# A change to a kernel

A Trainium2 kernel in raw Bass. Each change is traced through the code before it is run; then its result is given, and at the end why.

## The inputs

From the reference program:

~~~python
kernel_name = 'mk_flamingo_gated_d1_seqx_r4_070a16'
~~~

The reference program's inputs, by name, type and shape:

~~~text
x: float32 [16, 112, 256]
ctx_1024: float32 [16, 375, 256]
mask_BxS2_if0: int32 [16, 375]
g_xattn: float32 [1]
g_ffn: float32 [1]
L0_xattn_Wq: float32 [256, 256]
L0_xattn_Wk: float32 [256, 256]
L0_xattn_Wv: float32 [256, 256]
L0_xattn_Wo: float32 [256, 256]
L0_xattn_bo: float32 [256]
L0_ffn_ln_w: float32 [256]
L0_ffn_ln_b: float32 [256]
L0_ffn_router_w: float32 [256, 8]
L0_ffn_gate_w: float32 [8, 256, 512]
L0_ffn_up_w: float32 [8, 256, 512]
L0_ffn_down_w: float32 [8, 512, 256]
L0_ffn_sh_gate: float32 [256, 512]
L0_ffn_sh_up: float32 [256, 512]
L0_ffn_sh_down: float32 [512, 256]
~~~

## The kernel

This version passes the check below. Parts that the changes do not touch are left out, as marked.

~~~python
from contextlib import ExitStack
import concourse.bass as bass
from concourse import mybir
F32 = mybir.dt.float32
F32R = mybir.dt.float32r
BF16 = mybir.dt.bfloat16
I32 = mybir.dt.int32
U32 = mybir.dt.uint32
ALU = mybir.AluOpType
ACT = mybir.ActivationFunctionType
AX = mybir.AxisListType
B, S, D = 16, 112, 256
NK = 375
H, HD = 16, 16
E, FF = 8, 512
EPS = 1e-5
P = 128
T = B * S
KC = D // P
FC = FF // P
KEY_CHUNKS = [(0, 128), (128, 128), (256, NK - 256)]
HH = H // 2
PARTS = 3
ROUNDED_PAIRS = [(0, 0), (0, 1), (1, 0)]
K_PARTS = [0, 1, 2, 0, 1, 0]
Q_PARTS = [0, 0, 0, 1, 1, 2]
NPAIR = len(K_PARTS)
ROWS = NPAIR * HD
SHIFT_ROWS = 2
STACK = ROWS + SHIFT_ROWS
VW = HD + 1
HQ = HH * S
NB = 4 * S // 32
G, GB = 4, 4
GT = GB * S
TILES = (T + E * (P - 1)) // P
SLOTS = 3
assert TILES % SLOTS == 0
XROW = D + 1
NOBODY = 1 << 20
def build(nc, x, ctx, g_xattn, g_ffn, Wq, Wk, Wv, Wo, bo, ln_w, ln_b, router_w, gate_w, up_w, down_w,
          sh_gate, sh_up, sh_down, out):
    stack = ExitStack()
    with stack:
        def sem(name):
            return stack.enter_context(nc.semaphore(name))
        def sb(name, shape, dt=F32, scope=stack):
            return scope.enter_context(nc.sbuf_tensor(name, shape, dt))
        def bank(name, n=1):
            return stack.enter_context(nc.psum_tensor(name, [P, n * 512], F32))
        def need(eng, s, count):
            if not (isinstance(count, int) and count <= 0):
                eng.wait_ge(s, count)
        k_dram = nc.dram_tensor("k_parts_dram", [B, 2, PARTS, HD, HH, NK], BF16).ap()
        q_dram = nc.dram_tensor("q_parts_dram", [2, NPAIR, HD, HH, T], BF16).ap()
        xs_dram = nc.dram_tensor("sorted_rows_dram", [TILES * P, XROW], F32).ap()
        resid_dram = nc.dram_tensor("resid_dram", [T, D], F32).ap()
# ... lines 58 to 76 left out
        negmax = sb("negmax", [S, H])
        mparts = sb("mparts", [S, H, SHIFT_ROWS], BF16)
        lower = sb("lower", [S, S])
        ones = sb("ones", [S, P])
        iota_e = sb("iota_e", [S, E])
        iota_t = sb("iota_t", [P, TILES])
        start_t = sb("start_t", [P, TILES])
        raw = ExitStack()
        wraw = sb("wraw", [P, 4, KC, D], scope=raw)
        woX = sb("woX", [P, KC, 4, 4, 2, HD], scope=raw)
        qr = [sb(f"qr{p}", [P, GT], scope=raw) for p in range(2)]
        raw.close()
        raw2 = ExitStack()
        sg_raw = sb("sg_raw", [P, KC, FF], scope=raw2)
        su_raw = sb("su_raw", [P, KC, FF], scope=raw2)
        rw_raw = sb("rw_raw", [P, KC, E], scope=raw2)
        raw2.close()
        sg_lo = sb("sg_lo", [P, KC, FF], F32R)
        su_lo = sb("su_lo", [P, KC, FF], F32R)
        rw_lo = sb("rw_lo", [P, KC, E], F32R)
        xn2 = sb("xn2", [S, GB, D])
        xf0 = sb("xf0", [S, GB, D])
        s1 = ExitStack()
        cin = [sb(f"cin{p}", [P, 3, D], scope=s1) for p in range(2)]
        ctxT = [sb(f"ctxT{p}", [P, 2, KC, NK + 1], F32R, scope=s1) for p in range(2)]
        kp = sb("kp", [P, 2, PARTS, NK], BF16, scope=s1)
        kr = sb("kr", [P, 2, NK], scope=s1)
        vst = [sb(f"vst{p}", [P, 3, H, VW], scope=s1) for p in range(2)]
        wkT = sb("wkT", [P, 2, KC, D], F32R, scope=s1)
        wvT = sb("wvT", [P, 2, KC, D], F32R, scope=s1)
        zrow = sb("zrow", [P, XROW], scope=s1)
        kst = [sb(f"kst{p}", [STACK, H * NK + 16], BF16, scope=s1) for p in range(2)]
        qst = [sb(f"qst{p}", [STACK, H * S], BF16, scope=s1) for p in range(2)]
        s0 = ExitStack()
        wqT = sb("wqT", [P, KC, D], scope=s0)
        xn = sb("xn", [S, GB, D], scope=s0)
        xnT = [sb(f"xnT{p}", [P, KC, GT], scope=s0) for p in range(2)]
        qp = [[sb(f"qp{p}{o}", [P, PARTS, GT], BF16, scope=s0) for o in range(2)] for p in range(2)]
        s0.close()
        pT = [sb(f"pT{hh}", [P, 3, HQ], scope=s1) for hh in range(2)]
        turned = sb("turned", [P, NB, 32], scope=s1)
        rec = sb("rec", [P, NB], scope=s1)
        scaled = sb("scaled", [P, NB, 32], scope=s1)
        att = sb("att", [P, 4 * S], scope=s1)
        s1.close()
        s2 = ExitStack()
        eg = sb("eg", [P, E, KC, FF], scope=s2)
        xe = sb("xe", [S, B, XROW], scope=s2)
        s3 = ExitStack()
        xf = [xf0, sb("xf1", [S, GB, D], scope=s3)]
        passed = sb("passed", [P, TILES * E], scope=s3)
        before = sb("before", [S, B + 1, E], scope=s3)
        rank = sb("rank", [S, B, E], scope=s3)
        sg_hi = sb("sg_hi", [P, KC, FF], F32R, scope=s3)
        su_hi = sb("su_hi", [P, KC, FF], F32R, scope=s3)
        rw_hi = sb("rw_hi", [P, KC, E], F32R, scope=s3)
        sg, su, rw = (sg_hi, sg_lo), (su_hi, su_lo), (rw_hi, rw_lo)
        xfT = [sb(f"xfT{p}", [P, 2, KC, GT], F32R, scope=s3) for p in range(2)]
        silu = [sb(f"silu{p}", [P, GT], scope=s3) for p in range(2)]
        hT = sb("hT", [P, FC, GT], scope=s3)
        lgT = sb("lgT", [E, GT], scope=s3)
        s3.close()
        tg_round = [sb(f"tg_round{p}", [P, KC * FF], F32R, scope=s2) for p in range(SLOTS)]
        tg_rest = sb("tg_rest", [P, KC * FF], F32R, scope=s2)
        tu = sb("tu", [P, 2, KC * FF], F32R, scope=s2)
        td = sb("td", [P, 2, FC * D], F32R, scope=s2)
        gact = sb("gact", [P, FF], scope=s2)
        hrow = sb("hrow", [P, FF], scope=s2)
        xsT = sb("xsT", [P, 2, KC * P], F32R, scope=s2)
        hrT = sb("hrT", [P, 2, FC * P], F32R, scope=s2)
        lg = sb("lg", [S, GB, E], scope=s2)
        top = sb("top", [S, GB], scope=s2)
        score = sb("score", [S, GB], scope=s2)
        eq = sb("eq", [S, GB, E], scope=s2)
        pick = sb("pick", [S, GB], scope=s2)
        hot = sb("hot", [S, B, E], scope=s2)
        tot = sb("tot", [P, E], scope=s2)
        tot_i = sb("tot_i", [P, E], I32, scope=s2)
        ntile = sb("ntile", [P, E], scope=s2)
        upto = sb("upto", [P, E], scope=s2)
        first_row = sb("first_row", [P, E], scope=s2)
        texp = sb("texp", [P, TILES], scope=s2)
        texp_i = sb("texp_i", [P, TILES], I32, scope=s2)
        pos = sb("pos", [S, B], scope=s2)
        pos_i = sb("pos_i", [S, B], U32, scope=s2)
        xs = [sb(f"xs{p}", [P, XROW], scope=s2) for p in range(SLOTS)]
        who = [sb(f"who{p}", [P, 1], U32, scope=s2) for p in range(SLOTS)]
        resid = [sb(f"resid{p}", [P, D], scope=s2) for p in range(SLOTS)]
        s2.close()
        pair = bank("pair", 2)
        single = [bank(f"single{n}") for n in range(2, 8)]
        b0, b1 = pair[:, 0:512], pair[:, 512:1024]
        b2, b3, b4, b5, b6, b7 = (s[:, :] for s in single)
        ident_z, ident_ok, identb_ok = sem("ident_z"), sem("ident_ok"), sem("identb_ok")
        fill_ok = sem("fill_ok")
        wk_in, wv_in = sem("wk_in"), sem("wv_in")
        w2_in = sem("w2_in")
        x_in, small_in, sh_in = sem("x_in"), sem("small_in"), sem("sh_in")
        exp_in = sem("exp_in")
        zero_out = sem("zero_out")
        ones_v, pad_ok, turn_base = sem("ones_v"), sem("pad_ok"), sem("turn_base")
        wox_ok = sem("wox_ok")
        wT_done, wT_ok, wlo_ok = sem("wT_done"), sem("wT_ok"), sem("wlo_ok")
        woT_done, woT_ok = sem("woT_done"), sem("woT_ok")
        st_ok = sem("st_ok")
        lnv = sem("lnv")
        rs_ok = sem("rs_ok")
        xn_ok, xt_done = sem("xn_ok"), sem("xt_done")
        xt_a, xt_v = sem("xt_a"), sem("xt_v")
        qmm, q1_ok, qr_ok, q2_ok, q3_ok = sem("qmm"), sem("q1_ok"), sem("qr_ok"), sem("q2_ok"), sem("q3_ok")
        q_out = [[sem(f"q_out{p}{o}") for o in range(2)] for p in range(2)]
        tanh_ok, tb_ok, xb_ok = sem("tanh_ok"), sem("tb_ok"), sem("xb_ok")
        cin_in = [sem(f"cin_in{p}") for p in range(2)]
        ct_done = sem("ct_done")
        ct_hi, ct_lo = sem("ct_hi"), sem("ct_lo")
        kmm, vmm = sem("kmm"), sem("vmm")
        k1_ok, kr_ok, k2_ok, k3_ok = sem("k1_ok"), sem("kr_ok"), sem("k2_ok"), sem("k3_ok")
        v_a, v_v = sem("v_a"), sem("v_v")
        k_out = [sem(f"k_out{o}") for o in range(2)]
        k_in = [[sem(f"k_in{p}{hh}") for hh in range(2)] for p in range(2)]
        ones_k = sem("ones_k")
        smax, red = sem("smax"), sem("red")
        mp1, mp_ok = sem("mp1"), sem("mp_ok")
        mt_done, mt_ok = sem("mt_done"), sem("mt_ok")
        sc_done, exp_ok, pv_done = sem("sc_done"), sem("exp_ok"), sem("pv_done")
        turned_ok, rec_ok, scaled_ok, att_ok = sem("turned_ok"), sem("rec_ok"), sem("scaled_ok"), sem("att_ok")
        wo_done, x2_ok = sem("wo_done"), sem("x2_ok")
        const_ok, s2_init, s2_fill = sem("const_ok"), sem("s2_init"), sem("s2_fill")
        xn2_ok, xf_ok, xfb_ok = sem("xn2_ok"), sem("xf_ok"), sem("xfb_ok")
        xn2_scaled, base_ok = sem("xn2_scaled"), sem("base_ok")
        sw_hi, sw_lo = sem("sw_hi"), sem("sw_lo")
        xft_done, xft_hi, xft_lo = sem("xft_done"), sem("xft_hi"), sem("xft_lo")
        lgT_done, lgT_ok, lg_done = sem("lgT_done"), sem("lgT_ok"), sem("lg_done")
        rt = sem("rt")
        tanh_top, score_ok, xe_ok = sem("tanh_top"), sem("score_ok"), sem("xe_ok")
        g_done, u_done, silu_ok, h_ok = sem("g_done"), sem("u_done"), sem("silu_ok"), sem("h_ok")
        dn_done, y_ok, resid_out = sem("dn_done"), sem("y_ok"), sem("resid_out")
        rank_done, rk = sem("rank_done"), sem("rk")
        scat = sem("scat")
        xs_in = [sem(f"xs_in{p}") for p in range(SLOTS)]
        who_ok = sem("who_ok")
        resid_in = [sem(f"resid_in{p}") for p in range(SLOTS)]
        xst_done, xst_hi, xst_lo = sem("xst_done"), sem("xst_hi"), sem("xst_lo")
        tg_hi, tg_lo, tu_hi, tu_lo = sem("tg_hi"), sem("tg_lo"), sem("tu_hi"), sem("tu_lo")
        td_hi, td_lo = sem("td_hi"), sem("td_lo")
        gt_done, ut_done, gact_ok, hrow_ok = sem("gt_done"), sem("ut_done"), sem("gact_ok"), sem("hrow_ok")
        ht_done, hrt_hi, hrt_lo = sem("ht_done"), sem("hrt_hi"), sem("hrt_lo")
        dt_done, orow_ok = sem("dt_done"), sem("orow_ok")
        out_done = [sem(f"out_done{p}") for p in range(SLOTS)]
        ROUTER_STEPS = 6 + GB
        RANK_STEPS = 19
        def stats(ve, first, cols=slice(0, B)):
            me, mo = st[:, cols, 1], st[:, cols, 4]
            ve_, vo = st[:, cols, 2], st[:, cols, 5]
            nc.vector.tensor_tensor(mean[:, cols], me, mo, ALU.add).then_inc(lnv, 1)
            nc.vector.tensor_tensor(tmp[:, cols], me, mo, ALU.subtract).then_inc(lnv, 1)
            nc.vector.tensor_tensor(var[:, cols], ve_, vo, ALU.add).then_inc(lnv, 1)
            ve.wait_ge(lnv, first + 3)
            nc.vector.tensor_scalar(mean[:, cols], mean[:, cols], 0.5, None, ALU.mult).then_inc(lnv, 1)
            nc.vector.tensor_tensor(tmp[:, cols], tmp[:, cols], tmp[:, cols], ALU.mult).then_inc(lnv, 1)
            nc.vector.tensor_scalar(var[:, cols], var[:, cols], 1.0 / D, None, ALU.mult).then_inc(lnv, 1)
            ve.wait_ge(lnv, first + 6)
            nc.vector.scalar_tensor_tensor(out=var[:, cols], in0=tmp[:, cols], scalar=0.25, in1=var[:, cols],
                                           op0=ALU.mult, op1=ALU.add).then_inc(lnv, 1)
        STATS_STEPS = 7
        block = stack.enter_context(nc.Block())
        def g_lead(g):
            return 0 if g + 2 == G else 1
        def exists(b):
            return not isinstance(b, int) or b < B
        @block.sync
        def _(sp):
            def load_ctx(b, p):
                src = ctx[bass.ds(b, 1)]
                sp.dma_start(cin[p][:, 0:2, :], src[:, 0:256, :].rearrange("a (c p) d -> p (a c) d", p=P))\
                    .then_inc(cin_in[p], 16)
                sp.dma_start(cin[p][0:NK - 256, 2, :], src[:, 256:NK, :].rearrange("a p d -> (a p) d"))\
                    .then_inc(cin_in[p], 16)
            def load_ctx_after(b, p):
                sp.wait_ge(ct_done, 2 * b - 2)
                load_ctx(b, p)
            def weight(dst, w):
                return sp.dma_start(dst, w.rearrange("(k p) d -> p k d", p=P))
# ... lines 260 to 270 left out
            def store_keys(b, o):
                sp.wait_ge(k3_ok, 2 * b + o + 1)
                sp.dma_start(k_dram[bass.ds(b, 1), o].rearrange("a t d e k -> (d e) (a t) k"), kp[:, o, :, :])\
                    .then_inc(k_out[o], 16)
# ... lines 275 to 286 left out
            def store_queries(g):
                for o in range(2):
                    sp.wait_ge(q3_ok, 2 * g + o + 1)
                    row = 0
                    for part, n in enumerate((3, 2, 1)):
                        sp.dma_start(q_dram[o, row:row + n, :, :, g * GT:(g + 1) * GT].rearrange("t d e q -> (d e) t q"),
                                     qp[g % 2][o][:, part:part + 1, :].broadcast_to([P, n, GT])).then_inc(q_out[g % 2][o], 16)
                        row += n
# ... lines 295 to 311 left out
            def batch(b, p):
                if exists(b + 2):
                    store_keys(b + 2, 0)
                    store_keys(b + 2, 1)
                    load_stack(b + 2, p, 0)
                    load_stack(b + 2, p, 1)
                if exists(b + 4):
                    load_ctx_after(b + 4, p)
            def expert(e):
                for dst, w in ((eu, up_w), (ed, down_w)):
                    sp.dma_start(dst[:, bass.ds(e, 1), :, :],
                                 w[bass.ds(e, 1)].rearrange("e (k p) f -> p e k f", p=P)).then_inc(exp_in, 16)
# ... lines 324 to 344 left out
            def load_rows(t, p):
                need(sp, xst_done, t - 2)
                need(sp, who_ok, t - 2)
                sp.dma_start(xs[p][:, :], xs_dram[bass.ds(t * P, P), :]).then_inc(xs_in[p], 16)
# ... lines 349 to 355 left out
        def _(pe):
            def tr(out_, in_, n):
                return nc.tensor.transpose(out_, in_, ident[0:n, 0:n])
            pe.wait_ge(ident_ok, 1)
            def turn_weight(n, out_bank):
                for k in range(KC):
                    for o in range(KC):
                        mm = tr(out_bank[:, k * D + o * P:k * D + (o + 1) * P], wraw[:, n, o, k * P:(k + 1) * P], P)
                mm.then_inc(wT_done, 1)
            pe.wait_ge(wk_in, 16)
            turn_weight(0, b0)
            def turn_ctx(b, p, i, k):
                if k == 0:
                    pe.wait_ge(cin_in[p], 32 * i + 32)
                need(pe, (v_a, v_v)[k], b - 1)
                for c, (k0, n) in enumerate(KEY_CHUNKS):
                    mm = tr((b4, b5)[k][:, k0:k0 + n], cin[p][0:n, c, k * P:(k + 1) * P], n)
                mm.then_inc(ct_done, 1)
# ... lines 374 to 414 left out
            def turn_x(g):
                pe.wait_ge(xn_ok, GB * (g + 1))
                for k in range(KC):
                    need(pe, (xt_a, xt_v)[k], g)
                    for i in range(GB):
                        mm = tr((b6, b7)[k][:, i * S:(i + 1) * S], xn[:, i, k * P:(k + 1) * P], S)
                    mm.then_inc(xt_done, 1)
            def project_q(g, o):
                pe.wait_ge(xt_a, g + 1)
                pe.wait_ge(xt_v, g + 1)
                need(pe, qr_ok, 2 * g - 3 + o)
                for k in range(KC):
                    mm = nc.tensor.matmul((b0, b1, b2, b3)[2 * (g % 2) + o][:, 0:GT], wqT[:, k, o * P:(o + 1) * P],
                                          xnT[g % 2][:, k, :], start=(k == 0), stop=(k == KC - 1))
                mm.then_inc(qmm, 1)
# ... lines 430 to 438 left out
            def max_scores(b, p, heads):
                for h in heads:
                    if h % HH == 0:
                        pe.wait_ge(k_in[p][h // HH], 32 * (b - p) + 64)
                    need(pe, red, 16 * b + h - 1)
                    nc.tensor.matmul((b2, b3)[h % 2][0:S, 0:NK], qst[p][0:ROWS, h * S:(h + 1) * S],
                                     kst[p][0:ROWS, h * NK:(h + 1) * NK], start=True, stop=True).then_inc(smax, 1)
# ... lines 446 to 466 left out
            def values(b, p, hh):
                pe.wait_ge(exp_ok, 6 * b + 3 * hh + 3)
                if isinstance(b, int) and b == 0:
                    pe.wait_ge(turn_base, 1)
                if hh == 0:
# ... lines 472 to 482 left out
            def output(b, turns):
                pe.wait_ge(att_ok, b + 1)
                pe.wait_ge(mt_ok, turns)
                for g in range(4):
                    mm = nc.tensor.matmul(b7[0:S, 0:D], att[:, g * S:(g + 1) * S], woT[:, g, :],
                                          start=(g == 0), stop=(g == 3))
                mm.then_inc(wo_done, 1)
            def batch(b, p, i, first=False):
                nxt = exists(b + 1)
                keys = 2 * b + 5 if exists(b + 2) else 2 * B - 1
                def maxima(*heads):
                    if nxt:
                        max_scores(b + 1, 1 - p, heads)
                scores(b, p, 0, 0)
                maxima(0, 1)
                turn_max(b, p, 1)
                if not first:
                    values(b - 1, 1 - p, 1)
                maxima(2, 3)
# ... lines 502 to 517 left out
                maxima(10, 11)
                if not first:
                    output(b - 1, 2 * b + 3 if nxt else 2 * B)
                maxima(12, 13)
# ... lines 522 to 538 left out
            turn_max(0, 0, 0)
            batch(0, 0, 0, first=True)
            batch(1, 1, 0)
            with pe.Fori(1, B // 2 - 2) as i:
# ... lines 543 to 563 left out
            def turn_logits(g):
                pe.wait_ge(lgT_ok, g + 1)
                for i in range(GB):
                    mm = tr(b2[0:S, GT + i * E:GT + (i + 1) * E], lgT[:, i * S:(i + 1) * S], E)
                mm.then_inc(lg_done, 1)
# ... lines 569 to 577 left out
            def down(g, j):
                need(pe, y_ok, 2 * g - 1 + j)
                if g == 0 and j == 0:
                    pe.wait_ge(x2_ok, B)
                for i in range(2):
                    for f in range(FC):
                        if j == 0 and i == 0:
                            pe.wait_ge(h_ok, FC * g + f + 1)
                        at = (2 * j + i) * S
                        mm = nc.tensor.matmul((b7, b0)[j][0:S, i * D:(i + 1) * D], hT[:, f, at:at + S], sd[:, f, :],
                                              start=(f == 0), stop=(f == FC - 1))
                mm.then_inc(dn_done, 1)
            def ranks():
                pe.wait_ge(rt, ROUTER_STEPS * G)
# ... lines 592 to 622 left out
            TERMS = [(0, 0), (1, 0), (0, 1)]
            def turn_rows(t, p, i):
                pe.wait_ge(xs_in[p], 16 * i + 16)
                need(pe, xst_lo, t)
                for k in range(KC):
                    mm = tr(b0[:, k * P:(k + 1) * P], xs[p][:, k * P:(k + 1) * P], P)
                mm.then_inc(xst_done, 1)
# ... lines 630 to 653 left out
            def turn_hidden(t):
                pe.wait_ge(hrow_ok, t + 1)
                need(pe, hrt_lo, t)
                for f in range(FC):
                    mm = tr(b1[:, f * P:(f + 1) * P], hrow[:, f * P:(f + 1) * P], P)
                mm.then_inc(ht_done, 1)
# ... lines 660 to 672 left out
            def tile(t, p, i):
                gate(t, p)
                turn_hidden(t - 1)
                up(t)
                if not (isinstance(t, int) and t + 1 == TILES):
                    turn_rows(t + 1, (p + 1) % SLOTS, i + (p + 1) // SLOTS)
                tile_down(t - 1)
# ... lines 680 to 694 left out
        def _(act):
            def copy(o, i_, scale=1.0):
                return nc.scalar.activation(o, i_, ACT.Copy, scale=scale)
            def by_dim(w, src):
                return (w.rearrange("p k (o d e) -> p (k o) d e", o=2, d=HD),
                        src[:, 0:KC * D].rearrange("p (ko e d) -> p ko d e", e=HH, d=HD))
            def put_weight(n, w, src):
                act.wait_ge(wT_done, n + 1)
                for ko in range(4):
                    o_, i_ = by_dim(w, src)
                    mm = copy(o_[:, ko], i_[:, ko], scale=HD ** -0.5 if n == 2 else 1.0)
                mm.then_inc(wT_ok, 1)
            put_weight(0, wkT[:, 0], b0)
            def round_ctx(b, p, k):
                act.wait_ge(ct_done, 2 * b + k + 1)
                need(act, vmm, 2 * b - 2)
                copy(ctxT[p][:, 0, k, 0:NK], (b4, b5)[k][:, 0:NK]).then_inc(ct_hi, 1)
            def first_part(b, o):
                act.wait_ge(kmm, 2 * b + o + 1)
                need(act, k_out[o], 16 * b)
                copy(kp[:, o, 0, :], (b4, b5)[o][:, 0:NK]).then_inc(k1_ok, 1)
            def second_part(b, o):
                act.wait_ge(kr_ok, 2 * b + o + 1)
                copy(kp[:, o, 1, :], kr[:, o, :]).then_inc(k2_ok, 1)
            def put_values(b, p):
                act.wait_ge(vmm, 2 * b + 1)
                need(act, pv_done, 2 * b - 2)
                copy(vst[p][:, 0:2, :, 0:HD], b4.rearrange("p (c h d) -> p c h d", c=2, h=H)).then_inc(v_a, 1)
# ... lines 723 to 739 left out
            def put_x(g):
                act.wait_ge(xt_done, 2 * g + 1)
                need(act, qmm, 2 * g - 2)
                copy(xnT[g % 2][:, 0, :], b6[:, 0:GT]).then_inc(xt_a, 1)
            def q_first(g, o):
                act.wait_ge(qmm, 2 * g + o + 1)
                need(act, q_out[g % 2][o], 16 * PARTS * (g // 2))
                copy(qp[g % 2][o][:, 0, :], (b0, b1, b2, b3)[2 * (g % 2) + o][:, 0:GT]).then_inc(q1_ok, 1)
            def q_second(g, o):
                act.wait_ge(qr_ok, 2 * g + o + 1)
                copy(qp[g % 2][o][:, 1, :], qr[o][:, :]).then_inc(q2_ok, 1)
# ... lines 751 to 767 left out
            def put_max(b, p, hh):
                act.wait_ge(mt_done, 2 * b + hh + 1)
                need(act, sc_done, 6 * b - 12 + 3 * hh + 3)
                copy(qst[p][ROWS:STACK, hh * HQ:(hh + 1) * HQ], b7.bitcast(BF16)[ROWS:STACK, 0:HQ])\
                    .then_inc(mt_ok, 1)
# ... lines 773 to 790 left out
                exps(b, 1, 1)
                if exists(b + 3):
                    round_ctx(b + 3, 1 - p, 0)
                exps(b, 1, 2)
                if exists(b + 3):
                    round_ctx(b + 3, 1 - p, 1)
            put_values(0, 0)
            for k in range(KC):
                round_ctx(2, 0, k)
            put_max(0, 0, 0)
            act.wait_ge(q3_ok, 2 * G)
            for p in range(2):
                for o in range(2):
                    act.wait_ge(q_out[p][o], 16 * PARTS * G // 2)
            batch(0, 0)
            batch(1, 1)
            with act.Fori(1, B // 2 - 2) as i:
                batch(2 * i, 0)
                batch(2 * i + 1, 1)
            for b in range(B - 4, B):
                batch(b, b % 2)
            def round_xf(g):
                for k in range(KC):
                    act.wait_ge(xft_done, 2 * g + k + 1)
                    copy(xfT[g % 2][:, 0, k, :], (b0, b1)[k][:, 0:GT]).then_inc(xft_hi, 1)
            act.wait_ge(sh_in, 64)
            for hi, raw_ in ((sg_hi, sg_raw), (su_hi, su_raw), (rw_hi, rw_raw)):
                copy(hi[:, :, :], raw_[:, :, :]).then_inc(sw_hi, 1)
            def silu_chunk(g, f):
                n = FC * g + f
                act.wait_ge(g_done, n + 1)
                need(act, h_ok, n - 1)
                nc.scalar.activation(silu[f % 2][:, :], (b3, b5)[f % 2][:, 0:GT], ACT.Silu).then_inc(silu_ok, 1)
            def top_score(g):
                act.wait_ge(rt, ROUTER_STEPS * g + 2)
                need(act, xe_ok, GB * g)
                nc.scalar.activation(score[:, :], top[:, :], ACT.Tanh, scale=0.5).then_inc(tanh_top, 1)
            def group(g, last=False):
                for f in range(FC):
                    silu_chunk(g, f)
                    if f == g_lead(g) and not last:
                        round_xf(g + 1)
                if not last:
                    top_score(g + 1)
            round_xf(0)
            top_score(0)
            for g in range(G):
                group(g, last=(g == G - 1))
            def expert_of(t):
                return nc.scalar.value_load(texp_i[0:1, bass.ds(t, 1)], min_val=0, max_val=E - 1)
            def round_expert(e, whole, part, done):
                copy(part, whole[:, bass.ds(e, 1), :, :].rearrange("p a k f -> p (a k f)")).then_inc(done, 1)
            def round_gate(t, p, e):
                need(act, gt_done, t - 2)
                round_expert(e, eg, tg_round[p][:, :], tg_hi)
            def round_up(t, e):
                need(act, ut_done, t)
                round_expert(e, eu, tu[:, 0, :], tu_hi)
            def round_down(t, e):
                need(act, dt_done, t)
                round_expert(e, ed, td[:, 0, :], td_hi)
            def round_rows(t):
                act.wait_ge(xst_done, t + 1)
                copy(xsT[:, 0, :], b0[:, 0:D]).then_inc(xst_hi, 1)
            def gate_silu(t):
                act.wait_ge(gt_done, t + 1)
                need(act, hrow_ok, t)
                nc.scalar.activation(gact[:, :], b3, ACT.Silu).then_inc(gact_ok, 1)
            def round_hidden(t):
                act.wait_ge(ht_done, t + 1)
                copy(hrT[:, 0, :], b1).then_inc(hrt_hi, 1)
            act.wait_ge(rk, RANK_STEPS)
            act.wait_ge(exp_in, 16 * 3 * E)
            act.wait_ge(h_ok, FC * G)
            def tile(t, p):
                last = isinstance(t, int) and t + 1 == TILES
                further = isinstance(t, int) and t + 2 >= TILES
                this = expert_of(t)
                if not last:
                    following = expert_of(t + 1)
                if not further:
                    second = expert_of(t + 2)
                if not (isinstance(t, int) and t == 0):
                    round_hidden(t - 1)
                gate_silu(t)
                if not last:
                    round_rows(t + 1)
                    round_up(t + 1, following)
                round_down(t, this)
                if not further:
                    round_gate(t + 2, (p + 2) % SLOTS, second)
            e = expert_of(0)
            round_gate(0, 0, e)
            round_rows(0)
            round_up(0, e)
            round_gate(1, 1, expert_of(1))
            for p in range(SLOTS):
                tile(p, p)
            with act.Fori(1, TILES // SLOTS - 1) as i:
                for p in range(SLOTS):
                    tile(SLOTS * i + p, p)
            for p in range(SLOTS):
                tile(TILES - SLOTS + p, p)
            round_hidden(TILES - 1)
        @block.vector
        def _(ve):
            ve.wait_ge(ident_ok, 1)
            nc.vector.tensor_copy(identb[:, :], ident[:, :]).then_inc(identb_ok, 1)
            for p in range(2):
                nc.vector.memset(vst[p][:, :, :, :], 1.0).then_inc(ones_v, 1)
                nc.vector.memset(ctxT[p][:, :, :, NK:NK + 1].bitcast(F32), 0.0).then_inc(pad_ok, 1)
            def put_wo():
                ve.wait_ge(woT_done, 1)
                for n in range(2):
                    nc.vector.tensor_copy(woT[:, 2 * n:2 * n + 2, :].rearrange("p g d -> p (g d)"), (b3, b7)[n])\
                        .then_inc(woT_ok, 1)
            def spread_wo():
                ve.wait_ge(w2_in, 32)
                ve.wait_ge(fill_ok, 1)
                for o in range(KC):
                    last = nc.vector.tensor_copy(woX[:, o, :, :, 0, :],
                                                 wraw[:, 3, o, :].rearrange("p (g j d) -> p g j d", g=4, j=4))
                last.then_inc(wox_ok, 1)
            def rest_ctx(b, p):
                for k in range(KC):
                    ve.wait_ge(ct_hi, 2 * b + k + 1)
                    if k == 0:
                        need(ve, vmm, 2 * b - 2)
                    nc.vector.tensor_tensor(ctxT[p][:, 1, k, 0:NK], (b4, b5)[k][:, 0:NK], ctxT[p][:, 0, k, 0:NK],
                                            ALU.subtract).then_inc(ct_lo, 1)
            def by_dim(w, src):
                return (w.rearrange("p k (o d e) -> p (k o) d e", o=2, d=HD),
                        src[:, 0:KC * D].rearrange("p (ko e d) -> p ko d e", e=HH, d=HD))
            def rest_wk():
                ve.wait_ge(wT_ok, 1)
                hi, src = by_dim(wkT[:, 0], b0)
                lo, _ = by_dim(wkT[:, 1], b0)
                for ko in range(4):
                    last = nc.vector.tensor_tensor(lo[:, ko], src[:, ko], hi[:, ko], ALU.subtract)
                last.then_inc(wlo_ok, 1)
            def rest_wv():
                ve.wait_ge(wT_ok, 2)
                nc.vector.tensor_tensor(wvT[:, 1].rearrange("p k d -> p (k d)"), b1,
                                        wvT[:, 0].rearrange("p k d -> p (k d)"), ALU.subtract).then_inc(wlo_ok, 1)
            def rest(b, o):
                ve.wait_ge(k1_ok, 2 * b + o + 1)
                need(ve, k3_ok, 2 * b - 1 + o)
                nc.vector.tensor_tensor(kr[:, o, :], (b4, b5)[o][:, 0:NK], kp[:, o, 0, :], ALU.subtract).then_inc(kr_ok, 1)
            def put_values(b, p):
                ve.wait_ge(vmm, 2 * b + 2)
                need(ve, pv_done, 2 * b - 2)
                n = KEY_CHUNKS[2][1]
                nc.vector.tensor_copy(vst[p][0:n, 2, :, 0:HD], b5[0:n, 0:D].rearrange("p (h d) -> p h d", h=H)).then_inc(v_v, 1)
            def statistics(b):
                nc.vector.bn_stats(st[:, bass.ds(b, 1), :].rearrange("p a n -> p (a n)"),
                                   xall[:, bass.ds(b, 1), :].rearrange("p a n -> p (a n)")).then_inc(st_ok, 1)
            rest_wk()
            rest_ctx(0, 0)
            rest_wv()
            ve.wait_ge(x_in, 16)
            for b in range(4):
                statistics(b)
            for o in range(2):
                rest(0, o)
            for b in range(4, 8):
                statistics(b)
            rest_ctx(1, 1)
            for b in range(8, B):
                statistics(b)
            ve.wait_ge(st_ok, B)
            stats(ve, 0)
            spread_wo()
            def norm_x(g):
                need(ve, xt_done, 2 * g)
                for i in range(GB):
                    b = GB * g + i
                    nc.vector.tensor_scalar(xn[:, i, :], xall[:, b, :], mean[:, b:b + 1], rstd[:, b:b + 1],
                                            ALU.subtract, ALU.mult).then_inc(xn_ok, 1)
            def put_x(g):
                ve.wait_ge(xt_done, 2 * g + 2)
                need(ve, qmm, 2 * g - 2)
                nc.vector.tensor_copy(xnT[g % 2][:, 1, :], b7[:, 0:GT]).then_inc(xt_v, 1)
            def q_rest(g, o):
                ve.wait_ge(q1_ok, 2 * g + o + 1)
                need(ve, q3_ok, 2 * g - 1 + o)
                nc.vector.tensor_tensor(qr[o][:, :], (b0, b1, b2, b3)[2 * (g % 2) + o][:, 0:GT], qp[g % 2][o][:, 0, :],
                                        ALU.subtract).then_inc(qr_ok, 1)
# ... lines 978 to 991 left out
            def maxima(b, heads):
                for h in heads:
                    ve.wait_ge(smax, 16 * b + h + 1)
                    if h % HH == 0:
                        need(ve, mp_ok, 2 * b - 1 + h // HH)
                    nc.vector.tensor_reduce(negmax[:, h:h + 1], (b2, b3)[h % 2][0:S, 0:NK], AX.X, ALU.max,
                                            negate=True).then_inc(red, 1)
# ... lines 999 to 1006 left out
            def turn_out(b):
                ve.wait_ge(pv_done, 2 * b + 2)
                need(ve, scaled_ok, b)
                nc.vector.transpose(turned[:, :, :].rearrange("p a n -> p (a n)"), b6[:, 0:4 * S]).then_inc(turned_ok, 1)
                ve.wait_ge(turned_ok, b + 1)
                nc.vector.reciprocal(rec[:, :], turned[:, :, HD]).then_inc(rec_ok, 1)
            def turn_back(b):
                ve.wait_ge(scaled_ok, b + 1)
                need(ve, wo_done, b)
                nc.vector.transpose(att[:, :], scaled[:, :, :].rearrange("p a n -> p (a n)")).then_inc(att_ok, 1)
            def add_attention(b):
                ve.wait_ge(wo_done, b + 1)
                xb = xall[:, bass.ds(b, 1), :].rearrange("p a n -> p (a n)")
                nc.vector.scalar_tensor_tensor(out=xb, in0=b7[0:S, 0:D], scalar=tanhs[0:S, 0:1], in1=xb,
                                               op0=ALU.mult, op1=ALU.add).then_inc(x2_ok, 1)
            def statistics_of_output(b):
                ve.wait_ge(x2_ok, b + 1)
                statistics(b)
            def batch(b, p, first=False):
                nxt = exists(b + 1)
                if nxt:
                    maxima(b + 1, (0, 1))
                if not first:
                    turn_out(b - 1)
                if nxt:
# ... lines 1032 to 1034 left out
                if nxt:
                    maxima(b + 1, (4, 5))
                if not first:
                    turn_back(b - 1)
                if exists(b + 2):
                    rest(b + 2, 1)
                if nxt:
# ... lines 1042 to 1045 left out
                    maxima(b + 1, (10, 11))
                if not first:
                    add_attention(b - 1)
                if nxt:
                    maxima(b + 1, (12, 13, 14, 15))
                    split_max(b + 1, 1)
                if exists(b + 3):
                    rest_ctx(b + 3, 1 - p)
                if not first:
                    statistics_of_output(b - 1)
            nc.vector.memset(b6, 0.0).then_inc(turn_base, 1)
# ... lines 1057 to 1065 left out
            ve.wait_ge(xb_ok, 1)
            batch(0, 0, first=True)
            batch(1, 1)
            with ve.Fori(1, B // 2 - 2) as i:
                batch(2 * i, 0)
                batch(2 * i + 1, 1)
            def normalise(g):
                need(ve, base_ok, g)
                for i in range(GB):
                    b = GB * g + i
                    nc.vector.tensor_scalar(xn2[:, i, :], xall[:, b, :], mean[:, b:b + 1], rstd[:, b:b + 1],
                                            ALU.subtract, ALU.mult).then_inc(xn2_ok, 1)
            def normalise_again(g):
                need(ve, xft_done, 2 * g - 2)
                for i in range(GB):
                    ve.wait_ge(xn2_ok, GB * g + i + 1)
                    nc.vector.scalar_tensor_tensor(out=xf[g % 2][:, i, :], in0=xn2[:, i, :],
                                                   scalar=rstd2[:, GB * g + i:GB * g + i + 1],
                                                   in1=lnw[:, :], op0=ALU.mult, op1=ALU.mult).then_inc(xf_ok, 1)
# ... lines 1085 to 1098 left out
            def rest_xf(g):
                for k in range(KC):
                    ve.wait_ge(xft_hi, 2 * g + k + 1)
                    nc.vector.tensor_tensor(xfT[g % 2][:, 1, k, :], (b0, b1)[k][:, 0:GT], xfT[g % 2][:, 0, k, :],
                                            ALU.subtract).then_inc(xft_lo, 1)
            def put_logits(g):
                ve.wait_ge(lgT_done, g + 1)
                nc.vector.tensor_copy(lgT[:, :], b2[0:E, 0:GT]).then_inc(lgT_ok, 1)
# ... lines 1107 to 1139 left out
            def hidden(g, f):
                n = FC * g + f
                ve.wait_ge(silu_ok, n + 1)
                ve.wait_ge(u_done, n + 1)
                if f == 0:
                    need(ve, dn_done, 2 * g)
                nc.vector.tensor_tensor(hT[:, f, :], silu[f % 2][:, :], (b4, b6)[f % 2][:, 0:GT], ALU.mult).then_inc(h_ok, 1)
            def add_shared(g, j):
                ve.wait_ge(dn_done, 2 * g + j + 1)
                if j == 0:
                    ve.wait_ge(base_ok, g + 1)
                xb = xall[:, GB * g + 2 * j:GB * g + 2 * j + 2, :]
                nc.vector.scalar_tensor_tensor(out=xb, in0=(b7, b0)[j][0:S, :].rearrange("p (a n) -> p a n", a=2),
                                               scalar=tanhs[0:S, 1:2], in1=xb, op0=ALU.mult, op1=ALU.add).then_inc(y_ok, 1)
# ... lines 1154 to 1191 left out
            nc.vector.memset(before[:, 0, :], 0.0).then_inc(s2_init, 1)
            ve.wait_ge(const_ok, 4)
            ve.wait_ge(s2_init, 1)
            router(0)
            rows_to_route(0)
            for g in range(G):
                for f in range(FC):
                    if g + 2 == G and f == FC - 1:
                        router(g + 1)
                    hidden(g, f)
                    if g + 1 < G and f == g_lead(g):
                        rest_xf(g + 1)
                    if g + 1 < G and f == g_lead(g) + 1:
                        put_logits(g + 1)
                        if g == G - 3:
                            ve.wait_ge(rs_ok, 14)
                            normalise(g + 2)
                if g + 2 < G:
                    router(g + 1)
                    rows_to_route(g + 1)
                if g == 0:
                    ve.wait_ge(st_ok, 2 * B)
                    stats(ve, 2 * STATS_STEPS, slice(B - GB, B))
                if g + 2 == G:
                    tiles_and_places()
                    rows_to_route(g + 1)
                add_shared(g, 0)
                if g + 3 < G:
                    normalise(g + 2)
                if g + 2 < G:
                    normalise_again(g + 2)
                add_shared(g, 1)
            def expert_of(t):
                return nc.vector.value_load(texp_i[0:1, bass.ds(t, 1)], min_val=0, max_val=E - 1)
            def rest_expert(e, whole, rounded, rest, done):
                nc.vector.tensor_tensor(rest, whole[:, bass.ds(e, 1), :, :].rearrange("p a k f -> p (a k f)"),
                                        rounded, ALU.subtract).then_inc(done, 1)
            def rest_gate(t, p, e):
                ve.wait_ge(tg_hi, t + 1)
                need(ve, gt_done, t)
                rest_expert(e, eg, tg_round[p][:, :], tg_rest[:, :], tg_lo)
            def rest_up(t, e):
                ve.wait_ge(tu_hi, t + 1)
                rest_expert(e, eu, tu[:, 0, :], tu[:, 1, :], tu_lo)
            def rest_rows(t):
                ve.wait_ge(xst_hi, t + 1)
                nc.vector.tensor_tensor(xsT[:, 1, :], b0[:, 0:D], xsT[:, 0, :], ALU.subtract).then_inc(xst_lo, 1)
            def hidden_rows(t):
                ve.wait_ge(gact_ok, t + 1)
                ve.wait_ge(ut_done, t + 1)
                need(ve, ht_done, t)
                nc.vector.tensor_tensor(hrow[:, :], gact[:, :], b4, ALU.mult).then_inc(hrow_ok, 1)
            def take_who(t, p, i):
                ve.wait_ge(xs_in[p], 16 * i + 16)
                need(ve, out_done[p], 16 * i)
                nc.vector.tensor_copy(who[p][:, :], xs[p][:, D:XROW].bitcast(U32)).then_inc(who_ok, 1)
            def rest_hidden(t):
                ve.wait_ge(hrt_hi, t + 1)
                nc.vector.tensor_tensor(hrT[:, 1, :], b1, hrT[:, 0, :], ALU.subtract).then_inc(hrt_lo, 1)
            def finish_rows(t, p, i):
                ve.wait_ge(dt_done, t + 1)
                ve.wait_ge(resid_in[p], 16 * i + 16)
                nc.vector.scalar_tensor_tensor(out=resid[p][:, :], in0=b7[:, 0:D], scalar=tanhs[:, 1:2], in1=resid[p][:, :],
                                               op0=ALU.mult, op1=ALU.add).then_inc(orow_ok, 1)
            def tile(t, p, i):
                following = None
                if not (isinstance(t, int) and t + 1 == TILES):
                    following = expert_of(t + 1)
                rest_hidden(t - 1)
                take_who(t, (p + 1) % SLOTS, i + (p + 1) // SLOTS)
                if following is not None:
                    rest_gate(t + 1, (p + 2) % SLOTS, following)
                    rest_rows(t + 1)
                hidden_rows(t)
                if following is not None:
                    rest_up(t + 1, following)
                finish_rows(t - 1, p, i)
            take_who(0, 0, 0)
            e = expert_of(0)
            rest_gate(0, 0, e)
            rest_rows(0)
            rest_up(0, e)
            e = expert_of(1)
            rest_gate(1, 1, e)
            hidden_rows(0)
            rest_rows(1)
            rest_up(1, e)
            for p in range(SLOTS):
                tile(1 + p, p, 0)
            with ve.Fori(1, TILES // SLOTS - 1) as i:
                for p in range(SLOTS):
                    tile(SLOTS * i + p + 1, p, i)
            for p in range(SLOTS - 1):
                tile(TILES - SLOTS + p + 1, p, TILES // SLOTS - 1)
            rest_hidden(TILES - 1)
            finish_rows(TILES - 1, SLOTS - 1, TILES // SLOTS - 1)
        @block.gpsimd
        def _(pool):
            nc.gpsimd.memset(ident[:, :], 0.0).then_inc(ident_z, 1)
            pool.wait_ge(ident_z, 1)
            nc.gpsimd.affine_select(out=ident[:, :], in_=ident[:, :], compare_op=ALU.not_equal, fill=1.0, base=0,
                                    pattern=[[-1, P]], channel_multiplier=1).then_inc(ident_ok, 1)
            nc.gpsimd.memset(woX[:, :, :, :, :, :], 0.0).then_inc(fill_ok, 1)
            nc.gpsimd.memset(zrow[:, 0:D], 0.0).then_inc(fill_ok, 1)
            nc.gpsimd.memset(zrow[:, D:XROW].bitcast(I32), NOBODY).then_inc(fill_ok, 1)
            nc.gpsimd.memset(mhalf[:, :], -0.5).then_inc(fill_ok, 1)
            nc.gpsimd.memset(ones[:, :], 1.0).then_inc(fill_ok, 1)
            pool.wait_ge(fill_ok, 5)
            nc.gpsimd.affine_select(out=lower[:, :], in_=ones[:, 0:S], compare_op=ALU.is_gt, fill=0.0, base=0,
                                    pattern=[[1, S]], channel_multiplier=-1).then_inc(const_ok, 1)
            for dst, first, step, n in ((iota_e, E, 1, E), (iota_t, 0, 1, TILES), (start_t, 0, P, TILES)):
                nc.gpsimd.iota(dst[:, :], pattern=[[step, n]], base=first, channel_multiplier=0,
                               allow_small_or_imprecise_dtypes=True).then_inc(const_ok, 1)
            pool.wait_ge(const_ok, 4)
            for p in range(2):
                need(pool, ones_k, 2 * p)
                nc.gpsimd.memset(kst[p][ROWS:STACK, :], 1.0).then_inc(ones_k, 1)
                nc.gpsimd.memset(kst[p][0:ROWS, H * NK:H * NK + 16], 0.0).then_inc(ones_k, 1)
            pool.wait_ge(ones_k, 4)
            def third_part(b, o):
                pool.wait_ge(k2_ok, 2 * b + o + 1)
                nc.gpsimd.tensor_tensor(kp[:, o, 2, :], kr[:, o, :], kp[:, o, 1, :], ALU.subtract).then_inc(k3_ok, 1)
            for o in range(2):
                third_part(0, o)
            pool.wait_ge(lnv, STATS_STEPS)
            pool.wait_ge(fill_ok, 4)
            nc.gpsimd.tensor_scalar(tmp[:, :], var[:, :], EPS, 1.0, ALU.add, ALU.mult).then_inc(rs_ok, 1)
            pool.wait_ge(rs_ok, 1)
            nc.gpsimd.tensor_tensor(rstd[:, :], tmp[:, :], mhalf[:, :], ALU.pow).then_inc(rs_ok, 1)
            for o in range(2):
                third_part(1, o)
            for g in range(G):
                for o in range(2):
                    pool.wait_ge(q2_ok, 2 * g + o + 1)
                    nc.gpsimd.tensor_tensor(qp[g % 2][o][:, 2, :], qr[o][:, :], qp[g % 2][o][:, 1, :], ALU.subtract)\
                        .then_inc(q3_ok, 1)
            pool.wait_ge(ones_k, 4)
            pool.wait_ge(tanh_ok, 1)
            nc.gpsimd.tensor_scalar(bo_b[:, :], bo_b[:, :], tanhs[0:S, 0:1], 0.0, ALU.mult, ALU.add).then_inc(tb_ok, 1)
            pool.wait_ge(tb_ok, 1)
            pool.wait_ge(xn_ok, B)
            nc.gpsimd.tensor_tensor(xall[:, :, :], xall[:, :, :], bo_b[:, None, :].broadcast_to([S, B, D]),
                                    ALU.add).then_inc(xb_ok, 1)
            def rsqrt(first, cols):
                def step(n, out_, a, b_, op):
                    pool.wait_ge(rs_ok, n)
                    nc.gpsimd.tensor_tensor(out_[:, cols], a[:, cols], b_[:, cols], op).then_inc(rs_ok, 1)
                def plus_eps(src):
                    nc.gpsimd.tensor_scalar(tmp[:, cols], src[:, cols], EPS, 1.0, ALU.add, ALU.mult).then_inc(rs_ok, 1)
                pool.wait_ge(lnv, STATS_STEPS * (2 + (first - 2) // 6))
                plus_eps(var)
                step(first + 1, rstd, tmp, mhalf, ALU.pow)
                step(first + 2, tmp, var, rstd, ALU.mult)
                step(first + 3, tmp, tmp, rstd, ALU.mult)
                pool.wait_ge(rs_ok, first + 4)
                plus_eps(tmp)
                step(first + 5, rstd2, tmp, mhalf, ALU.pow)
            def shift(g):
                pool.wait_ge(xf_ok, GB * g + GB)
                nc.gpsimd.tensor_tensor(xf[g % 2][:, :, :], xf[g % 2][:, :, :], lnb[:, None, :].broadcast_to([S, GB, D]), ALU.add)\
                    .then_inc(xfb_ok, 1)
            def base(g):
                nc.gpsimd.tensor_scalar(xn2[:, :, :], xn2[:, :, :], tanhs[0:S, 1:2], 0.0, ALU.mult, ALU.add)\
                    .then_inc(xn2_scaled, 1)
                pool.wait_ge(xn2_scaled, g + 1)
                xg = xall[:, GB * g:GB * g + GB, :]
                nc.gpsimd.tensor_tensor(xg, xg, xn2[:, :, :], ALU.add).then_inc(base_ok, 1)
            def scale_out(b):
                pool.wait_ge(rec_ok, b + 1)
                need(pool, att_ok, b)
                nc.gpsimd.tensor_tensor(scaled[:, :, :], turned[:, :, :], rec[:, :, None].broadcast_to([P, NB, 32]),
                                        ALU.mult).then_inc(scaled_ok, 1)
            def batch(b):
                scale_out(b - 1)
                if exists(b + 2):
                    third_part(b + 2, 0)
                    third_part(b + 2, 1)
            for o in range(2):
                third_part(2, o)
            batch(1)
            with pool.Fori(2, B - 2) as b:
                batch(b)
            batch(B - 2)
            rsqrt(2, slice(0, B - GB))
            shift(0)
            batch(B - 1)
            base(0)
            scale_out(B - 1)
            shift(1)
            base(1)
            rsqrt(8, slice(B - GB, B))
            nc.gpsimd.iota(xe[:, :, D].bitcast(I32), pattern=[[S, B]], base=0, channel_multiplier=1).then_inc(s2_fill, 1)
            for p in range(SLOTS):
                nc.gpsimd.memset(resid[p][:, :], 0.0).then_inc(s2_fill, 1)
            for g in range(2, G):
                shift(g)
                base(g)
            pool.wait_ge(rk, RANK_STEPS)
            pool.wait_ge(s2_fill, 1 + SLOTS)
            for b in range(B):
                pool.wait_ge(xe_ok, b + 1)
                nc.gpsimd.indirect_dma_start(out=xs_dram[:, :], out_offset=bass.IndirectOffsetOnAxis(ap=pos_i[:, b:b + 1], axis=0),
                                             in_=xe[:, b, :], in_offset=None).then_inc(scat, 16)
            def fetch(t):
                p = t % SLOTS
                pool.wait_ge(who_ok, t + 1)
                nc.gpsimd.indirect_dma_start(out=resid[p][:, :], out_offset=None, in_=resid_dram[:, :],
                                             in_offset=bass.IndirectOffsetOnAxis(ap=who[p][:, 0:1], axis=0),
                                             bounds_check=T - 1, oob_is_err=False).then_inc(resid_in[p], 16)
            def expert_of(t):
                return nc.gpsimd.value_load(texp_i[0:1, t:t + 1], min_val=0, max_val=E - 1)
            def rest_down(t, e):
                pool.wait_ge(td_hi, t + 1)
                nc.gpsimd.tensor_tensor(td[:, 1, :], ed[:, bass.ds(e, 1), :, :].rearrange("p a k f -> p (a k f)"),
                                        td[:, 0, :], ALU.subtract).then_inc(td_lo, 1)
            def store(t):
                p = t % SLOTS
                pool.wait_ge(orow_ok, t + 1)
                nc.gpsimd.indirect_dma_start(out=out.rearrange("b s d -> (b s) d"),
                                             out_offset=bass.IndirectOffsetOnAxis(ap=who[p][:, 0:1], axis=0),
                                             in_=resid[p][:, :], in_offset=None,
                                             bounds_check=T - 1, oob_is_err=False).then_inc(out_done[p], 16)
            pool.wait_ge(resid_out, 16 * G)
            fetch(0)
            e = expert_of(0)
            for t in range(TILES):
                rest_down(t, e)
                if t + 1 < TILES:
                    e = expert_of(t + 1)
                    fetch(t + 1)
                if t > 0:
                    store(t - 1)
            store(TILES - 1)
            for p in range(SLOTS):
                pool.wait_ge(out_done[p], 16 * TILES // SLOTS)
_OUTS = [((B, S, D), "float32")]
def kernel(**inputs):
    import numpy as _np
    import concourse.bacc as _bacc
    from concourse.bass_utils import run_bass_kernel_spmd as _run
    nc = _bacc.Bacc("TRN2", target_bir_lowering=False, num_devices=1)
    names = ["x", "ctx_1024", "g_xattn", "g_ffn", "L0_xattn_Wq", "L0_xattn_Wk", "L0_xattn_Wv", "L0_xattn_Wo",
             "L0_xattn_bo", "L0_ffn_ln_w", "L0_ffn_ln_b", "L0_ffn_router_w", "L0_ffn_gate_w", "L0_ffn_up_w",
             "L0_ffn_down_w", "L0_ffn_sh_gate", "L0_ffn_sh_up", "L0_ffn_sh_down"]
    arrays, args = {}, []
    for name in names:
        a = _np.ascontiguousarray(inputs[name])
        arrays[f"in_{name}"] = a
        args.append(nc.dram_tensor(f"in_{name}", a.shape, mybir.dt.from_np(a.dtype), kind="ExternalInput").ap())
    shape, dtype = _OUTS[0]
    args.append(nc.dram_tensor("out_0", shape, mybir.dt.from_np(_np.dtype(dtype)), kind="ExternalOutput").ap())
    build(nc, *args)
    r = _run(nc, [arrays], core_ids=[0])
    return r.results[0]["out_0"]
~~~

## The check

Each version is built for the chip and then run in the instruction-level simulator with its race detector on. The run must end, and the outputs must be finite and agree with the reference within bounds. A version can fail by a data race, a semaphore race, a deadlock, NaN or inf, wrong values, a read of memory that it has not written, or a refusal by the build. The simulator fills memory that was never written with NaN and refuses most reads of bytes that still belong to an earlier tile.

## Change 1, to the kernel above

~~~diff
--- before.py
+++ after.py
@@ -151,7 +151,6 @@
         pick = sb("pick", [S, GB], scope=s2)
         hot = sb("hot", [S, B, E], scope=s2)
         tot = sb("tot", [P, E], scope=s2)
-        tot_i = sb("tot_i", [P, E], I32, scope=s2)
         ntile = sb("ntile", [P, E], scope=s2)
         upto = sb("upto", [P, E], scope=s2)
         first_row = sb("first_row", [P, E], scope=s2)
@@ -865,25 +864,29 @@
             def tile(t, p):
                 last = isinstance(t, int) and t + 1 == TILES
                 further = isinstance(t, int) and t + 2 >= TILES
-                this = expert_of(t)
+                first = isinstance(t, int) and t == 0
+                if not first:
+                    this = expert_of(t)
                 if not last:
                     following = expert_of(t + 1)
                 if not further:
                     second = expert_of(t + 2)
-                if not (isinstance(t, int) and t == 0):
+                if not first:
                     round_hidden(t - 1)
                 gate_silu(t)
                 if not last:
                     round_rows(t + 1)
                     round_up(t + 1, following)
-                round_down(t, this)
+                if not first:
+                    round_down(t, this)
                 if not further:
                     round_gate(t + 2, (p + 2) % SLOTS, second)
             e = expert_of(0)
             round_gate(0, 0, e)
+            round_up(0, e)
+            round_down(0, e)
+            round_gate(1, 1, expert_of(1))
             round_rows(0)
-            round_up(0, e)
-            round_gate(1, 1, expert_of(1))
             for p in range(SLOTS):
                 tile(p, p)
             with act.Fori(1, TILES // SLOTS - 1) as i:
@@ -1266,11 +1269,11 @@
                 if following is not None:
                     rest_up(t + 1, following)
                 finish_rows(t - 1, p, i)
-            take_who(0, 0, 0)
             e = expert_of(0)
             rest_gate(0, 0, e)
+            rest_up(0, e)
+            take_who(0, 0, 0)
             rest_rows(0)
-            rest_up(0, e)
             e = expert_of(1)
             rest_gate(1, 1, e)
             hidden_rows(0)
@@ -1411,11 +1414,13 @@
                                              out_offset=bass.IndirectOffsetOnAxis(ap=who[p][:, 0:1], axis=0),
                                              in_=resid[p][:, :], in_offset=None,
                                              bounds_check=T - 1, oob_is_err=False).then_inc(out_done[p], 16)
+            pool.wait_ge(dn_done, 2 * G)
+            rest_down(0, expert_of(0))
             pool.wait_ge(resid_out, 16 * G)
             fetch(0)
-            e = expert_of(0)
             for t in range(TILES):
-                rest_down(t, e)
+                if t > 0:
+                    rest_down(t, e)
                 if t + 1 < TILES:
                     e = expert_of(t + 1)
                     fetch(t + 1)
~~~

### Trace

1. The diff, hunk by hunk.
 - The declaration `tot_i` ([P, 8] I32, 32 bytes per partition, scope `s2`) goes. Tensors of `s2` declared after it move down by 32 bytes.
 - ScalarE `tile`: for static t = 0 the lines `this = expert_of(t)` and `round_down(t, this)` are skipped. Touches `td[:, 0, :]`, `td_hi`.
 - ScalarE prologue: becomes `round_gate(0)`, `round_up(0)`, `round_down(0)`, `round_gate(1)`, `round_rows(0)`. Touches `tg_round`, `tu`, `td`, `xsT`, bank b0.
 - VectorE prologue: `rest_up(0, e)` moves ahead of `take_who(0, 0, 0)` and `rest_rows(0)`; `expert_of(0)` and `rest_gate(0)` also come before `take_who`.
 - Pool: `pool.wait_ge(dn_done, 2 * G)` and `rest_down(0, expert_of(0))` now stand before the `resid_out` wait; the loop skips `rest_down` at t = 0.

2. `tot_i`. No printed line names it. `tiles_and_places`, where it could appear, is left out, so its use there is not visible and is not assumed. The 32-byte shift moves `ntile` through `resid`. With TILES = (1792 + 1016) // 128 = 21, `s2` runs: `eg` 32768, `xe` to 49216, then `tg_round` and the rest to 92224, then `lg` and small tensors. `tot_i` sat near 93200, over the tail of `pT` (about 72700 to 94200 in `s1`). `xs` and `resid` lie over `turned`, `scaled` and `att`, before and after.

3. Does the shift expose an early `resid` memset? Pool issues it after `rsqrt(8, ...)`, which waits `lnv` at 7 * 3 = 21. The third `stats` waits `st_ok` at 32, reached only after `statistics_of_output(15)`, which waits `x2_ok` 16, which needs `wo_done` 16. Batch 15 has then finished reading `att` and `scaled`, so 32 bytes make no difference.

4. Aliasing of the early buffers. From the common start after `xe` (call it 0), `s3` holds: `xf1` 0–4096, `passed` to 4768, `before` to 5312, `rank` to 5824, `sg_hi` to 9920, `su_hi` to 14016, `rw_hi` to 14080, `xfT0` to 21248, `xfT1` to 28416, `silu0` to 30208, `silu1` to 32000, `hT` to 39168, `lgT` to 40960. After `s3.close()`: `tg_round` 0–12288, `tg_rest` to 16384, `tu` to 24576, `td` to 32768. So `td[:, 0]` is 24576–28672 (`xfT1` and 256 bytes of `silu0`), and `td[:, 1]` is 28672–32768 (`silu0`, `silu1`, the first 768 bytes of `hT`).

5. ScalarE `round_down(0, e)`. Could `xfT1` or `silu0` still be in use? Ahead of it stands `act.wait_ge(h_ok, FC * G)`, that is 16. Each `hidden` waits `silu_ok` and `u_done` and reads `silu`, so 16 increments mean all `silu` reads and all gate and up matmuls of group 3 are over. `ed` has landed because `act.wait_ge(exp_in, 16 * 3 * E)` comes first, at 384. `need(act, dt_done, 0)` emits nothing, correctly for a first use.

6. Pool `rest_down(0)`. It writes `td[:, 1, :]` over `hT[0:768 bytes]`, which the shared `down` matmuls read. `h_ok` does not cover those reads. The added `pool.wait_ge(dn_done, 2 * G)` waits for 8 increments: two per group, four groups, the last on the final matmul. The Trainium skill's TensorE page says matmuls start and complete in program order, so all `hT` reads are finished. The `silu` bytes are covered because `down` itself waits `h_ok`. The read of `td[:, 0]` is guarded by `td_hi` 1, and that also carries the `exp_in` wait for `ed`. `texp_i` follows Pool's own `rk` wait. The operands are SBUF only.

7. ScalarE `round_gate(1)` no longer follows `round_rows(0)`, whose `xst_done` wait implied that scatters and row loads were complete. It writes 4096–8192: `passed`, `before`, `rank`, part of `sg_hi`. Does any scatter read those? `indirect_dma_start` reads `pos_i` and `xe`, both outside this range. `sg_hi` is finished by `h_ok` 16. `passed`, `before` and `rank` belong to the ranking, whose lines are left out; ScalarE waits `rk` 19, and `tiles_and_places()` is issued in VectorE's g = 2 trip, before every `hidden` of g = 3. The Trainium skill gives VectorE a strict FIFO queue, and `h_ok` 16 comes after that work.

8. VectorE `rest_up(0, e)` writes `tu[:, 1, :]`, 20480–24576, over `xfT0` and `xfT1`. It waits `tu_hi` 1, which ScalarE gives after `h_ok` 16, so the gate and up matmuls are done. `rest_gate(0)` still waits `tg_hi` 1.

9. VectorE `expert_of(0)` formerly stood behind `take_who(0)`, whose `xs_in` wait implied that the rank steps had finished. Is `texp_i` now read too early on the same engine? The Vector page warns that DRAIN does not secure a read after a write. Between the `texp_i` write and the load stand the g = 3 `hidden` instructions and `add_shared(3, 1)`, which waits `dn_done` 8. That count needs PE past `h_ok` 13 to 16, incremented by VectorE instructions issued after the `texp_i` write. The chain VectorE to PE to VectorE therefore orders the load after that write.

10. Counts. `tg_hi` order: gate 0, gate 1, then gate t+2 from `tile(t)`. `tu_hi`: 0, then 1 in `tile(0)`, needing `ut_done` 1. `td_hi`: tile 0 once from the prologue, then `round_down(1)` in `tile(1)` needing `dt_done` 1; middle trip t = 9 needs `dt_done` 9; last t = 20 gives `td_hi` 21. In the `Fori`, `first` is False because t is not an int, so `this` is defined. Pool: t = 0 outside, 1 to 20 inside, 21 `td_lo` increments. `e` is reassigned by `expert_of(t + 1)` at t = 0 before `rest_down(1, e)`, so dropping the initial `e` leaves no unbound name.

11. Deadlock. ScalarE's first three rounds and `round_gate(1)` need no VectorE or Pool action beyond `rk`, `exp_in`, `h_ok`. VectorE `rest_gate(0)` and `rest_up(0)` need only ScalarE. `take_who(0)` needs `xs_in`, fed after Pool's scatters, which precede the new Pool waits. Pool then waits `dn_done` 8 (PE, fed by `h_ok` and `y_ok`) and `td_hi` 1 (ScalarE); `fetch(0)` follows and feeds `resid_in`, first wanted by `finish_rows(0)`. `rest_gate(1)` needs `gt_done` 1, whose inputs come from `round_rows(0)` on ScalarE and `rest_rows(0)`, both earlier in their queues. No cycle is visible.

12. Weighing. The riskiest new access is Pool's early write of `td[:, 1, :]` over `hT`; `pool.wait_ge(dn_done, 2 * G)` closes it. Next is the early `texp_i` load on VectorE, closed through `h_ok` and `dn_done`. What remains open is only an unseen use of `tot_i`, for which no printed line gives evidence. The forecast is a pass.

Verdict before the run: it passes the check (chance of passing: 86 in 100).

### Result

The version passed the check.

## Why change 1 passed

A near version failed with a data race:

~~~text
RaceCondition: Single-core race (core 0)
WRITE(td) without proper synchronization with prior op READ(hT) which is PE instruction #3072, but this WRITE is only synchronized with PE instructions through #3071.
Prior Instruction I-2864 :  PE Matmult wait:S[h_ok]>=13 out=[dt.float32@single7_set:[[512, 112], [1, 256]]] in=[dt.float32@sd_set:[[1024, 128], [1, 256]], dt.float32@hT_set:[[1792, 128], [1, 112]]] start_tensor_calc=True stop_tensor_calc=False tile_size=(128, 128) tile_position=(0, 0) 
[cut]
~~~

From that version to this one:

~~~diff
--- before.py
+++ after.py
@@ -152,5 +152,4 @@
         hot = sb("hot", [S, B, E], scope=s2)
         tot = sb("tot", [P, E], scope=s2)
-        tot_i = sb("tot_i", [P, E], I32, scope=s2)
         ntile = sb("ntile", [P, E], scope=s2)
         upto = sb("upto", [P, E], scope=s2)
@@ -1416,4 +1415,5 @@
                                              in_=resid[p][:, :], in_offset=None,
                                              bounds_check=T - 1, oob_is_err=False).then_inc(out_done[p], 16)
+            pool.wait_ge(dn_done, 2 * G)
             rest_down(0, expert_of(0))
             pool.wait_ge(resid_out, 16 * G)
~~~

The easiest place to break was Pool's early `rest_down(0, expert_of(0))`. Recounted from the start of `s3`, `td[:, 1, :]` covers bytes 28672 to 32768 and `hT` starts at 32000. The last 768 bytes written are therefore bytes that the shared `down` matmuls read.

The write's other guard, `pool.wait_ge(td_hi, t + 1)`, reaches ScalarE's `act.wait_ge(h_ok, FC * G)`. `h_ok` 16 orders the gate and up matmuls, but not the `down` reads that come after `h_ok`. `pool.wait_ge(dn_done, 2 * G)` waits for all 8 increments, the last on the final `down` matmul. The TensorE page has matmuls complete in program order, so every `hT` read is over.

The near version lacks that line. Its message names WRITE(`td`) against READ(`hT`), synchronized with PE only through #3071 while the read is #3072. The read waits `h_ok` >= 13 and writes `single7`, which fits `down(3, 0)`. The writer's own line is cut; Pool's `rest_down(0)` is likely, since `td[:, 0, :]` ends at 28672, below `hT`.

In the kernel before the change, `rest_down(0)` followed `fetch(0)`, whose `who_ok` wait follows VectorE's `add_shared(3, 1)` and its `dn_done` 8. The rule comes from the code's layout and the message. The passing version on a chip: not run.

The trace in hindsight. The forecast was right. Step 6 decided it, with step 4's byte map: it asked whether `h_ok` covers the `hT` reads, found that it does not, and closed the access with `dn_done` 8. The near version's message confirms that exact pair.

The recount agrees on 21 tiles, `td` against `hT`, `lnv` 21, `dn_done` 8 and 21 `td_hi` increments.

Step 2 left an unseen use of `tot_i` open, and the successful build settles that. Steps 7 and 9 rested partly on the left-out `tiles_and_places`; the pass found no race in the simulator there.

To carry over. When a write into reused SBUF is moved ahead of waits that used to precede it, lay out the old tensors' bytes under it and check that a remaining wait counts the last reader of each. Here a semaphore that the reader itself waits on (`h_ok`) did not cover that reader.
